# A change to a kernel

A Trainium2 kernel in raw Bass. Each change is traced through the code before it is run; then its result is given, and at the end why.

## The inputs

From the reference program:

~~~python
kernel_name = 'mk_adj_preln_d4_adj_256_5be0ea'
~~~

The reference program's inputs, by name, type and shape:

~~~text
x: float32 [4096, 256]
adj: int32 [4096, 4096]
L0_gnn_W: float32 [256, 256]
L0_gnn_a: float32 [4, 128]
L1_gnn_W: float32 [256, 256]
L1_gnn_a: float32 [512, 1]
L2_gnn_weights: float32 [4, 256, 64]
L2_gnn_biases: float32 [4, 64]
L2_gnn_phis: float32 [4, 128, 1]
L3_gnn_Wq: float32 [256, 256]
L3_gnn_bq: float32 [256]
L3_gnn_Wk: float32 [256, 256]
L3_gnn_bk: float32 [256]
L3_gnn_Wv: float32 [256, 256]
L3_gnn_bv: float32 [256]
~~~

## The kernel

This version passes the check below. Parts that the changes do not touch are left out, as marked.

~~~python
import concourse.bass as bass
from concourse import mybir
from contextlib import ExitStack
F32 = mybir.dt.float32
BF16 = mybir.dt.bfloat16
FP8 = mybir.dt.float8e4
I32 = mybir.dt.int32
I16 = mybir.dt.int16
ALU = mybir.AluOpType
ACT = mybir.ActivationFunctionType
AX = mybir.AxisListType.X
P = 128
N = 4096
D = 256
T = N // P
SLOTS = 24
KT = 10
EC = KT * P
# ... lines 19 to 21 left out
HC = 6
# ... lines 23 to 29 left out
LOW = 2 * (3 * D + 8) + (3 * D + 8) + 4 * 264 + 2 * D + 4 * P
class Layer:
    def __init__(self, n, heads, slope, big):
        self.n, self.heads, self.slope, self.big = n, heads, slope, big
        self.hd = D // heads
# ... lines 35 to 38 left out
def wide(ap, axis, n):
    a = ap.unsqueeze(axis)
    shape = list(a.shape)
    shape[axis] = n
    return a.to_broadcast(shape)
class Steps:
    def __init__(self, sem):
        self.sem, self.n = sem, 0
# ... lines 47 to 73 left out
class Dense:
    def __init__(self, nc, ctx, own, io):
        self.io = io
        sem = lambda n: ctx.enter_context(nc.semaphore("g_" + n))
# ... lines 78 to 80 left out
        sb = lambda n, s, d=F32: own.enter_context(nc.sbuf_tensor("d_" + n, s, d))
        dr = lambda n, s: nc.dram_tensor("d_" + n, s, F32).ap()
# ... lines 83 to 94 left out
        self.wx = sb("wx", [P, 2, 3 * D])
# ... lines 96 to 99 left out
        self.hT = sb("hT", [P, 2, P])
# ... lines 101 to 106 left out
        self.vd, self.hd = dr("vd", [N, D]), dr("hd", [N, D])
# ... lines 108 to 143 left out
    def scalar(self, e):
# ... lines 145 to 149 left out
        ld, so, v0, a0 = 0, 1, 0, 0
        for L in LAYERS:
# ... lines 152 to 155 left out
            with e.Fori(0, T) as i:
# ... lines 157 to 165 left out
                else:
                    H = L.heads
# ... lines 168 to 173 left out
            ld, so, v0, a0 = ld + T, so + ns * T, v0 + nv * T, a0 + T
# ... lines 175 to 179 left out
            with e.Fori(0, T) as i:
# ... lines 181 to 193 left out
                for h in range(L.heads):
                    at = v0 + self.mask_steps(L) + hv * h
# ... lines 196 to 208 left out
            ld, so, v0, a0 = ld + al * T, so + T, v0 + av * T, a0 + aa * T
    def vector(self, e):
        st, x, h, pr, y = self.st, self.x, self.h, self.pr, self.y
        c16, a16, mk, wx, bx, ab = self.c16, self.a16, self.mk, self.wx, self.bx, self.ab
        ps = self.ps
        ld, v0, a0, p0 = 0, 0, 0, 0
        for L in LAYERS:
            H, hd = L.heads, L.hd
# ... lines 217 to 264 left out
            ld, v0, a0, p0 = ld + T, v0 + nv * T, a0 + T, p0 + np * T
# ... lines 266 to 331 left out
            ld, v0, a0, p0 = ld + al * T, v0 + av * T, a0 + aa * T, p0 + ap * T
    def tensor(self, e):
        ps, c16, a16 = self.ps, self.c16, self.a16
        v0, a0, p0 = 0, 0, 0
        e.wait_ge(self.made, 5)
        ld = 0
        for L in LAYERS:
            H, hd = L.heads, L.hd
# ... lines 340 to 342 left out
            with e.Fori(0, T) as i:
                e.wait_ge(self.vec, i * nv + (v0 + 6))
# ... lines 345 to 347 left out
                e.wait_ge(self.vec, i * nv + (v0 + 7))
# ... lines 349 to 355 left out
                if L.n == 3:
                    e.wait_ge(self.vec, i * nv + (v0 + 9))
                    for j in range(2):
                        for k in range(2):
                            at = D * j + P * k
                            m = e.transpose(ps[j % 2 + 3][:, P * k:P * k + P], self.pr[:, at:at + P], self.ident[:])
                        m.then_inc(self.mat)
            ld, v0, a0, p0 = ld + T, v0 + nv * T, a0 + T, p0 + np * T
            e.wait_ge(self.v_load, 16 * (5 if L.n == 3 else L.n + 1))
            av, ap, aa, al = self.attend_steps(L)
            with e.Fori(0, T) as i:
                if L.n == 3:
                    for g in range(8):
                        e.wait_ge(self.vec, i * av + (v0 + (1 if g < 2 else g)))
                        for k in range(4):
                            at = 512 * g + P * k
# ... lines 372 to 375 left out
                for h in range(H):
# ... lines 377 to 387 left out
                    for g in range(8):
                        e.wait_ge(self.vec, i * av + (v + 2 + max(0, g - 1)))
                        for k in range(4):
                            at = 512 * g + P * k
# ... lines 392 to 400 left out
            ld, v0, a0, p0 = ld + al * T, v0 + av * T, a0 + aa * T, p0 + ap * T
class Sparse:
    def __init__(self, nc, ctx, io, ps):
        self.io, self.ps = io, ps
        sem = lambda n: ctx.enter_context(nc.semaphore("s_" + n))
        two = lambda n: [sem(n + "0"), sem(n + "1")]
        self.v = sem("v")
        self.vs = Steps(self.v)
        self.made, self.copied = sem("made"), sem("copied")
        self.adj_in, self.x_in = [sem(f"adj{n}") for n in range(4)], [sem(f"x{n}") for n in range(8)]
        self.w_in, self.w_ok, self.bs_in, self.bs_ok = sem("w_in"), sem("w_ok"), sem("bs_in"), sem("bs_ok")
        self.gw_in, self.squared, self.normsq, self.rooted_w = sem("gw_in"), sem("sq"), sem("nsq"), sem("rw")
        self.shifted_w, self.conv, self.keyed = sem("sw"), sem("conv"), sem("keyed")
        self.piled, self.worded, self.found = sem("piled"), sem("worded"), sem("found")
        self.lists, self.lists_out, self.ruled, self.offset = sem("lists"), sem("lists_out"), sem("ruled"), sem("off")
        self.voted, self.votes, self.flagged, self.flag = sem("voted"), sem("votes"), sem("flagged"), sem("flag")
        self.iotas, self.begun, self.signed, self.spanned = sem("iotas"), sem("begun"), sem("signed"), sem("spanned")
        self.split, self.rowed, self.taken, self.listed = sem("split"), sem("rowed"), sem("taken"), sem("listed")
        self.rel_t, self.irt_ok, self.seg_ok, self.seg_in = sem("rel_t"), sem("irt"), sem("seg_ok"), sem("seg_in")
        self.var_ok, self.rooted, self.normed = sem("var"), sem("rooted"), sem("normed")
        self.hidden, self.turned, self.hT_ok = sem("hidden"), sem("turned"), sem("hT")
        self.projected, self.tabbed, self.tab_out, self.si_ok = sem("proj"), sem("tabbed"), two("tab"), sem("si")
        self.q_proj, self.q0_ok, self.r_ok, self.q1_ok = sem("q_proj"), sem("q0"), sem("r"), sem("q1")
        self.q2_ok, self.q_st, self.q_in, self.q_exp, self.q_mul = sem("q2"), sem("q_st"), two("q_in"), sem("qe"), sem("qm")
        self.gat, self.d0_in = [sem(f"gat{n}") for n in range(8)], two("d0")
        self.expanded, self.raw_ok, self.dotted = sem("expanded"), sem("raw"), sem("dotted")
        self.turned_raw, self.shifted, self.back, self.p_ok = sem("traw"), sem("shifted"), sem("back"), sem("p")
# ... lines 428 to 439 stand in the diff
        self.xs = sb("xs", [P, T, D])
        self.ST = sb("ST", [P, T, EC], FP8)
        ji = sb("ji", [P, T * SLOTS])
        self.lst = ji[:].rearrange("p (t s) -> p t s", t=T)
        self.irel, self.idx = (ji[:, T * KT * n:T * KT * (n + 1)].rearrange("p (t k) -> p t k", t=T) for n in range(2))
        self.idx = self.idx.bitcast(I32)
        self.bs, self.onesb = sb("bs", [3, 3 * D], BF16), sb("onesb", [3, P], BF16)
        self.stat = sb("stat", [P, 64])
        self.deg = sb("deg", [P, T])
        self.si3 = sb("si", [P, T, 3, 4], BF16)
# ... lines 450 to 455 stand in the diff
        self.small = early[:, 480:736].rearrange("p (s t) -> p s t", s=8)
        with ExitStack() as tables:
            s2 = lambda n, s, d=F32: sb(n, s, d, tables)
            self.wx, self.bx = s2("wx", [P, 2, 3 * D + 8]), s2("bx", [1, 3 * D + 8])
            self.tb = s2("tb", [P, 4 * 264])
# ... lines 461 to 463 left out
            with ExitStack() as own:
                s2 = lambda n, s, d=F32: sb(n, s, d, own)
# ... lines 466 to 478 left out
            with ExitStack() as own:
                s2 = lambda n, s, d=F32: sb(n, s, d, own)
# ... lines 481 to 486 left out
                self.sgn = u[:, EC:2 * EC].bitcast(BF16).rearrange("p (b n) -> p b n", b=2)
                self.rl = u[:, 2 * EC:2 * EC + T * 26].rearrange("p (t s) -> p t s", t=T)
                self.eq = u[:, 2 * EC + T * 26:2 * EC + T * 26 + 960].rearrange("p (c s) -> p c s", c=40)
                self.irt, self.seg = u[0:T, 0:EC], u[0:T, EC:EC + FW]
                self.segb = u[0:T, EC + FW:EC + FW + FW // 2].bitcast(BF16)
# ... lines 492 to 506 stand in the diff
        size = KT * L.row
        at = (0 if L.n == 3 else LOW) + t % L.ring * size
        return self.gb[:, at:at + n * size].rearrange("p (t k w) -> p t k w", t=n, k=KT)
    def landed(self, L, t):
        return 16 * KT * ((12 + t // L.ring if L.n == 3 else 4 * L.n + t // 8) + 1)
    def stored(self, l, m):
        return 16 * (8 * l + m // 2 + 1)
    def pcols(self, L):
        return slice(D - 4, D) if L.n == 3 else slice(D, D + L.heads)
    def pair_p(self, L, n):
        return self.rows(L, 2 * n, 2)[:, :, :, self.pcols(L)].rearrange("p t k h -> p k t h")
    def tile_p(self, L, t):
        return self.rows(L, t)[:, 0, :, self.pcols(L)]
    def out_bank(self, L, t):
# ... lines 521 to 528 stand in the diff
        ab = self.tmp[:, 0, :].rearrange("p (s n) -> p s n", s=2)
        for out, src in weight_loads(L, self.io, self.wx, self.bx, ab):
            self.sp_dma(e, out, src, self.w_in)
# ... lines 532 to 561 left out
    def sp_d0(self, e, L, n):
        b, H, G = n % 2, L.heads, 16 * L.n + n
        if G >= 2:
            e.wait_ge(self.shifted, G - 1)
        for half in range(2):
# ... lines 567 to 578 stand in the diff
    def sp_layer(self, e, L, lo, hi):
        if lo == 0:
# ... lines 581 to 584 left out
            if L.n == 1:
                e.wait_ge(self.sym_ok, 1)
                self.sp_dma(e, self.sym_d, self.sym_i(), self.sym)
            if L.n == 2:
                e.wait_ge(self.bs_ok, 1)
                self.sp_dma(e, self.bs[1:2, :], self.bias_part(1), self.bs_in)
# ... lines 591 to 599 stand in the diff
            if L.n == 2 and n > 1:
                self.sp_q_store(e, n - 2)
# ... lines 602 to 607 stand in the diff
        if hi == 16:
            if L.n == 2:
# ... lines 610 to 650 left out
    def gp_gather(self, e, L, t):
# ... lines 652 to 656 left out
        if t >= L.ring:
            e.wait_ge(self.agg, 3 * (T * L.n + t - L.ring + 1))
# ... lines 659 to 661 left out
    def gp_layer(self, e, L, lo, hi):
        if lo == 0:
# ... lines 664 to 667 left out
            if L.n == 3:
                e.wait_ge(self.q_proj, T)
# ... lines 670 to 673 left out
    def act_look(self, e):
        e.wait_ge(self.made, 3)
        e.activation(self.onesb[:], self.ones[0:3, :], ACT.Copy).then_inc(self.copied)
        e.activation(self.identb[:], self.ident[:], ACT.Copy).then_inc(self.copied)
        e.wait_ge(self.shifted_w, 1)
        e.activation(self.bits[:, 0:8], self.bits_i[:].bitcast(F32), ACT.Copy).then_inc(self.copied)
        e.activation(self.bits[:, 8:9], self.ones[:, 0:1], ACT.Copy).then_inc(self.copied)
        e.wait_ge(self.made, 8)
        e.activation(self.wrow[:], self.wrow_f[:].rearrange("p r w -> p (r w)"), ACT.Copy).then_inc(self.copied)
        for q in range(32):
# ... lines 684 to 687 left out
            e.activation(self.a8[:, q % 2], self.adj[:, r], ACT.Copy, saturate=False).then_inc(self.conv)
# ... lines 689 to 701 left out
            if q == 19:
# ... lines 703 to 706 left out
                e.activation(w[0:1, 0, :], self.bank(5)[0:1, :], ACT.Sqrt, scale=256.0).then_inc(self.rooted_w)
# ... lines 708 to 710 left out
    def act_keys(self, e, s):
# ... lines 712 to 715 left out
        e.activation(self.keys[:, s % 2].rearrange("p j (r w) -> p j r w", w=8), words[:, :, :, 0:8],
                     ACT.Copy).then_inc(self.keyed)
        e.activation(self.piles[:, s % 2], words[:, :, :, 8], ACT.Copy).then_inc(self.keyed)
    def act_hidden4(self, e, m):
# ... lines 720 to 722 left out
        for j in range(2):
            t = 2 * m + j
            e.activation(self.hb[:, j, :], self.xs[:, t, :], ACT.Relu, bias=st[:, 44 + t % 4:45 + t % 4],
                         scale=st[:, 40 + t % 4:41 + t % 4]).then_inc(self.hidden)
# ... lines 727 to 734 left out
    def act_root(self, e, l, m):
        st = self.stat
        e.wait_ge(self.var_ok, 16 * l - 8 + m + 1)
        e.activation(st[:, 18:20], st[:, 16:18], ACT.Sqrt).then_inc(self.rooted)
    def act_hidden(self, e, l, m):
        st = self.stat
        e.wait_ge(self.normed, 16 * l - 8 + m + 1)
        if l == 1:
            if m >= 2:
                e.wait_ge(self.tab_out[m % 2], self.stored(1, m - 2))
                e.wait_ge(self.si_ok, 16 + m - 1)
        else:
            e.wait_ge(self.turned, 16 * l + m)
        for j in range(2):
            t = 2 * m + j
            h = self.tbt[:, t % 4, 0:D] if l == 1 else self.hb[:, j, :]
            e.activation(h, self.xs[:, t, :], ACT.Relu, bias=st[:, 22 + j:23 + j],
                         scale=st[:, 20 + j:21 + j]).then_inc(self.hidden)
# ... lines 753 to 758 stand in the diff
        H = L.heads
        cols = D + 2 * H
        if l == 3:
            for j in range(2):
                t = 2 * m + j
                kv = self.tb[:, 512 * j:512 * j + 512]
                e.wait_ge(self.projected, T * 3 + t + 1)
                e.wait_ge(self.tab_out[j], 16 * (24 + t // 2))
                e.activation(kv, self.bank(7), ACT.Copy).then_inc(self.tabbed)
# ... lines 768 to 777 stand in the diff
            e.wait_ge(self.si_ok, 16 * l + m - 1)
        for j in range(2):
            t = 2 * m + j
            e.wait_ge(self.projected, T * l + t + 1)
            if l == 1:
                e.activation(self.hw(m)[:, j, :], self.bank(7, 0, D), ACT.Copy)
                e.activation(self.tbt[:, t % 4, D:cols], self.bank(7, D, 2 * H), ACT.Copy).then_inc(self.tabbed)
            else:
                e.activation(self.tbt[:, t % 4, 0:cols], self.bank(7, 0, cols), ACT.Copy).then_inc(self.tabbed)
        e.wait_ge(self.tabbed, T * l + 2 * m + 2)
# ... lines 788 to 818 stand in the diff
        e.wait_ge(self.dotted, 10 * (n + 1))
        for s in range(2):
            m = e.activation(twice[:, :, s, :], raw[:, 4 * s:4 * s + HC, :], ACT.Copy)
        m.then_inc(self.raw_ok)
    def act_exp(self, e, L, n):
# ... lines 824 to 838 stand in the diff
            if L.n == 3:
# ... lines 840 to 882 stand in the diff
        if L.n == 3:
            b = bx[0:1, 0:3 * D]
            e.tensor_copy(self.bs[0:1, :], b).then_inc(self.v)
            e.wait_ge(self.v, vs.up())
            e.tensor_tensor(b, b, self.bs[0:1, :], ALU.subtract).then_inc(self.v)
# ... lines 888 to 890 left out
            e.tensor_tensor(b, b, self.bias_part(1), ALU.subtract).then_inc(self.v)
# ... lines 892 to 896 left out
        for s in (1, 0):
            dst = D + (H if s == 0 else 0)
            e.tensor_tensor(prod, wx[:, :, 0:D], wide(ab[:, s, :], 1, 2), ALU.mult).then_inc(self.v)
# ... lines 900 to 903 left out
            if L.n == 2:
                e.tensor_tensor(prod[0:1, 0, :], bx[0:1, 0:D], ab[0:1, s, :], ALU.mult).then_inc(self.v)
# ... lines 906 to 909 left out
        e.nop().then_inc(self.w_ok)
# ... lines 911 to 925 left out
    def vec_norm(self, e, l, m):
# ... lines 927 to 932 left out
        e.scalar_tensor_tensor(st[:, 22:24], mv[:, :, 0], -1.0, st[:, 20:22], ALU.mult, ALU.mult).then_inc(self.normed)
    def vec_si(self, e, l, m):
        L, vs = LAYERS[l], self.vs
        H, a = L.heads, 2 * (m % 2)
        src = self.tbt[:, a:a + 2, D + H:D + 2 * H]
        si = [self.si3[:, 2 * m:2 * m + 2, n, 0:H] for n in range(3)]
        r = self.sr[:, 0:2 * H].rearrange("p (j h) -> p j h", j=2)
        e.wait_ge(self.tabbed, T * l + 2 * m + 2)
        e.tensor_copy(si[0], src).then_inc(self.v)
        e.wait_ge(self.v, vs.up())
        e.tensor_tensor(r, src, si[0], ALU.subtract).then_inc(self.v)
        e.wait_ge(self.v, vs.up())
        e.tensor_copy(si[1], r).then_inc(self.v)
        e.wait_ge(self.v, vs.up())
        if l == 1:
            x = self.xs[:, 2 * m:2 * m + 2, :]
            e.tensor_tensor(x, x, self.hw(m), ALU.add)
# ... lines 950 to 960 stand in the diff
        e.wait_ge(self.v, self.vs.up())
        e.tensor_scalar(self.bits_i[:], self.bits_i[:], 23, None, ALU.logical_shift_left).then_inc(self.shifted_w)
# ... lines 963 to 977 left out
    def vec_norm4(self, e, s):
# ... lines 979 to 994 left out
        e.scalar_tensor_tensor(st[:, 44:48], mv[:, :, 0], -1.0, st[:, 40:44], ALU.mult, ALU.mult).then_inc(self.normed)
    def vec_largest(self, e, to, values):
        vs, at = self.vs, [0] * 4
        for step in range(5):
            for j in range(4):
                if step:
                    e.wait_ge(self.v, at[j])
                a = 4 * step
                if step % 2 == 0:
                    e.max(to[:, j, a:a + 8], values[:, j, :]).then_inc(self.v)
                else:
                    e.match_replace(values[:, j, :], to[:, j, a - 4:a + 4], values[:, j, :], 0.0).then_inc(self.v)
# ... lines 1007 to 1012 left out
    def vec_decode(self, e, s):
# ... lines 1014 to 1025 left out
        e.tensor_scalar(base, wf, 16.0, -134.0, ALU.mult, ALU.add).then_inc(self.v)
        vs.up()
        e.tensor_tensor(rest, K, wf, ALU.subtract).then_inc(self.v)
        e.wait_ge(self.v, vs.up())
        for i in range(DEEP):
# ... lines 1031 to 1033 left out
            if i < DEEP - 1:
                e.tensor_tensor(rest3, rest3, top[:, :, i, :], ALU.subtract).then_inc(self.v)
# ... lines 1036 to 1038 left out
        e.tensor_tensor(top[:], exp[:], wide(base.rearrange("p (j n) -> p j n", j=4), 2, DEEP), ALU.add).then_inc(self.v)
        e.wait_ge(self.v, vs.up())
        e.scalar_tensor_tensor(self.cand[:].rearrange("p j c -> p (j c)"), all_(exp[:]), 0.0, all_(top[:]), ALU.is_gt,
                               ALU.mult).then_inc(self.v)
# ... lines 1043 to 1148 left out
        vs, H, G = self.vs, L.heads, 16 * L.n + n
# ... lines 1150 to 1171 left out
    def vec_dots(self, e, t):
        L = LAYERS[3]
# ... lines 1174 to 1176 left out
        g4 = self.rows(L, t)
        e.wait_ge(self.gat[t % L.ring], self.landed(L, t))
        for c in range(6):
            x = 5 * t + c
            part = lambda x: self.tmp[:, x % 3, :].rearrange("p (k d) -> p k d", k=2)
            if c < 5:
# ... lines 1183 to 1185 left out
                e.tensor_tensor(part(x), self.bank((0, 6)[x % 2]).rearrange("p (k d) -> p k d", k=2),
                                g4[:, 0, 2 * c:2 * c + 2, 0:D], ALU.mult).then_inc(self.q_mul)
# ... lines 1188 to 1191 left out
    def vec_shift(self, e, L, n):
        vs, H, G, b = self.vs, L.heads, 16 * L.n + n, n % 2
# ... lines 1194 to 1203 left out
        e.tensor_tensor(F, pc, F, ALU.subtract).then_inc(self.shifted)
    def vec_mutual(self, e, n):
        vs, L = self.vs, LAYERS[0]
# ... lines 1207 to 1215 left out
        e.tensor_tensor(met, theirs, wide(own, 2, SLOTS), ALU.is_equal).then_inc(self.v)
# ... lines 1217 to 1219 left out
        e.scalar_tensor_tensor(hit, hit, -1.0, irel, ALU.add, ALU.mult).then_inc(self.v)
# ... lines 1221 to 1225 left out
    def vec_symmetric(self, e):
        e.wait_ge(self.v, self.vs.n)
        e.reduce_sum(self.missed[:, 16:17], self.missed[:, 0:16], AX).then_inc(self.missed_ok)
# ... lines 1229 to 1242 stand in the diff
        x, y, em = self.xs[:, t, :], self.y, self.em
        rc = self.rc[:, t % 2, 0:H]
        e.wait_ge(self.agg, 3 * g + 3)
        e.reciprocal(rc, op).then_inc(self.v)
        e.wait_ge(self.v, vs.up())
        if L.n == 1:
            e.scalar_tensor_tensor(x, ov, rc, x, ALU.mult, ALU.add).then_inc(self.evac)
            e.wait_ge(self.evac, g + 1)
            return
        e.tensor_tensor(y[:].rearrange("p (h d) -> p h d", h=H), ov.rearrange("p (h d) -> p h d", h=H),
# ... lines 1253 to 1263 stand in the diff
    def vec_layer(self, e, L, lo, hi):
        l = L.n + 1
# ... lines 1266 to 1279 left out
        for n in range(lo, hi):
# ... lines 1281 to 1283 left out
            if L.n == 3:
# ... lines 1285 to 1290 left out
                if n < 14:
                    self.vec_dots(e, 2 * n + 4)
# ... lines 1293 to 1300 stand in the diff
                self.vec_scores(e, L, n + 1)
            self.vec_finish(e, L, 2 * n)
# ... lines 1303 to 1305 left out
                if L.n == 0:
                    self.vec_mutual(e, n + 1)
# ... lines 1308 to 1320 stand in the diff
                if L.n == 0:
# ... lines 1322 to 1328 stand in the diff
                    self.vec_r(e, m)
                    self.vec_q2(e, m)
                else:
                    self.vec_si(e, l, m)
    def pe_look(self, e):
# ... lines 1334 to 1361 left out
        e.matmul(self.bank(0, T, T), self.ones[:], self.deg[:], start=True, stop=True).then_inc(self.offset)
# ... lines 1363 to 1385 left out
    def pe_hidden(self, e, l, m):
        e.wait_ge(self.hidden, T * l + 2 * m + 2)
        e.wait_ge(self.hT_ok, 16 * l + m)
        for j in range(2):
            h = self.tbt[:, (2 * m + j) % 4, 0:D] if l == 1 else self.hb[:, j, :]
            for k in range(2):
                x = e.transpose(self.bank(6, D * j + P * k, P), h[:, P * k:P * k + P], self.ident[:])
        x.then_inc(self.turned)
    def pe_project(self, e, l, m):
        cols = D + 2 * LAYERS[l].heads
        e.wait_ge(self.hT_ok, 16 * l + m + 1)
        if m == 0:
            if l == 3:
                e.wait_ge(self.bs_in, 32)
            else:
                e.wait_ge(self.w_ok, l + 1)
        for j in range(2):
            t = 2 * m + j
            e.wait_ge(self.tabbed, T * l + t)
            a, b = (D, 3 * D) if l == 3 else (0, cols)
            o = self.bank(7, 0, b - a)
            for k in range(2):
                x = e.matmul(o, self.hT[:, j, k, :], self.wx[:, k, a:b], start=(k == 0), stop=(k == 1 and l < 2))
            if l == 2:
                x = e.matmul(o, self.ones[0:1, :], self.bx[0:1, a:b], start=False, stop=True)
# ... lines 1411 to 1423 stand in the diff
        e.wait_ge(self.si_ok, 16 * L.n + n + 1)
        for t in range(2):
            for k in range(KT):
# ... lines 1427 to 1442 left out
    def pe_turn(self, e, L, n):
        H, G = L.heads, 16 * L.n + n
# ... lines 1445 to 1447 left out
        e.wait_ge(self.p_ok, 2 * G)
# ... lines 1449 to 1451 left out
    def pe_turn_back(self, e, L, n):
        H, G = L.heads, 16 * L.n + n
        pt, F = self.bank(2, 0, HC * 4 * H), self.F[0:4 * H, :]
        e.wait_ge(self.shifted, G + 1)
        for k in range(HC):
# ... lines 1457 to 1474 stand in the diff
        if L.n == 1:
# ... lines 1476 to 1486 stand in the diff
        l = L.n + 1
        if lo == 0:
            if L.n == 1:
                e.wait_ge(self.missed_ok, 1)
                e.matmul(self.bank(2, 0, 1)[0:1, :], self.missed[:, 16:17], self.ones[:, 0:1], start=True,
                         stop=True).then_inc(self.met_sum)
                e.wait_ge(self.sym_ok, 1)
            if L.n == 3:
                e.wait_ge(self.tabbed, 4 * T)
                e.wait_ge(self.r_ok, 16)
# ... lines 1497 to 1505 left out
        for n in range(lo, hi):
            U = 3 * (T * L.n + 2 * n)
# ... lines 1508 to 1513 left out
            if 0 < n < 15:
                self.pe_hidden(e, l, n - 1)
            if n < 14:
                self.pe_turn(e, L, n + 1)
            self.pe_tile(e, L, U + 3)
            if n < 14:
# ... lines 1520 to 1544 stand in the diff
        if n < 15:
            if n < 14:
# ... lines 1547 to 1553 left out
SPLIT = 4
def program(nc, x, adj, W0, a0, W1, a1, weights, biases, phis, Wq, bq, Wk, bk, Wv, bv, out):
    io = dict(x=x, adj=adj, W0=W0, a0=a0, W1=W1, a1=a1, weights=weights, biases=biases, phis=phis,
              Wq=Wq, bq=bq, Wk=Wk, bk=bk, Wv=Wv, bv=bv, out=out)
    with ExitStack() as ctx:
# ... lines 1559 to 1562 left out
        halt = ctx.enter_context(nc.semaphore("halt"))
# ... lines 1564 to 1566 left out
        def chosen(e, sem, flag):
            e.wait_ge(sem, 16)
            return e.value_load(flag, min_val=0, max_val=1)
        @block.sync
        def _(e):
            s.sp_look(e)
            with e.If(chosen(e, s.flag, s.flag_d)):
                s.sp_edges(e)
                s.sp_layer(e, L0, 0, 16)
                s.sp_layer(e, L1, 0, SPLIT)
                with e.If(chosen(e, s.sym, s.sym_d)):
# ... lines 1578 to 1583 stand in the diff
            with e.If(chosen(e, s.flag, s.flag_d)):
                s.gp_edges(e)
                s.gp_layer(e, L0, 0, 16)
                s.gp_layer(e, L1, 0, SPLIT)
                with e.If(chosen(e, s.sym, s.sym_d)):
                    s.gp_layer(e, L1, SPLIT, 16)
                    s.gp_layer(e, L2, 0, 16)
                    s.gp_layer(e, L3, 0, 16)
                with e.Else():
# ... lines 1593 to 1603 stand in the diff
            s.act_look(e)
            with e.If(chosen(e, s.flag, s.flag_d)):
                s.act_edges(e)
                s.act_layer(e, L0, 0, 16)
                s.act_layer(e, L1, 0, SPLIT)
                with e.If(chosen(e, s.sym, s.sym_d)):
                    s.act_layer(e, L1, SPLIT, 16)
                    s.act_layer(e, L2, 0, 16)
                    s.act_layer(e, L3, 0, 16)
                with e.Else():
# ... lines 1614 to 1627 stand in the diff
            s.vec_look(e)
            with e.If(chosen(e, s.flag, s.flag_d)):
                s.vec_edges(e)
                s.vec_layer(e, L0, 0, 16)
                s.vec_layer(e, L1, 0, SPLIT)
                with e.If(chosen(e, s.sym, s.sym_d)):
                    s.vec_layer(e, L1, SPLIT, 16)
                    s.vec_layer(e, L2, 0, 16)
                    s.vec_layer(e, L3, 0, 16)
                with e.Else():
# ... lines 1638 to 1648 stand in the diff
            s.pe_look(e)
            with e.If(chosen(e, s.flag, s.flag_d)):
# ... lines 1651 to 1653 left out
                with e.If(chosen(e, s.sym, s.sym_d)):
                    s.pe_layer(e, L1, SPLIT, 16)
                    s.pe_layer(e, L2, 0, 16)
                    s.pe_layer(e, L3, 0, 16)
# ... lines 1658 to 1668 stand in the diff
def kernel(**inputs):
    import numpy as _np
# ... lines 1671 to 1683 left out
~~~

## The check

Each version is built for the chip and then run in the instruction-level simulator with its race detector on. The run must end, and the outputs must be finite and agree with the reference within bounds. A version can fail by a data race, a semaphore race, a deadlock, NaN or inf, wrong values, a read of memory that it has not written, or a refusal by the build. The simulator fills memory that was never written with NaN and refuses most reads of bytes that still belong to an earlier tile. The race detector takes semaphore waits and drains, with what follows from them, as order. Queue order serves between TensorE's matmuls and transposes, except in the row-tile case below; on another engine it does not order a compute instruction's write after an earlier compute instruction's read, whatever the distance. It also counts as data races, when nothing orders them, two engines on one PSUM bank and 32-partition quadrant, reads included; two matmuls from different row tiles of one tiling mode into one bank and quadrant; and two Pool instructions in which different Q7 cores both read or both write the same 16 partitions, the cores being counted from each operand's start partition. A wait on an engine's compute instruction covers its earlier compute instructions. Most reads of SBUF or PSUM bytes last written under another tensor's name are refused, padding included.

## Change 1, to the kernel above

~~~diff
--- before.py
+++ after.py
@@ -428,12 +428,14 @@
         self.ones_ok, self.weighed, self.staged, self.S_ok, self.agg = (sem(n) for n in ("one", "wei", "sta", "S", "agg"))
         self.evac, self.x_new, self.ex_in, self.ex_out = sem("evac"), sem("x_new"), sem("ex_in"), sem("ex_out")
         self.missed_ok, self.met_sum, self.sym_ok, self.sym = sem("missed"), sem("met"), sem("sym_ok"), sem("sym")
+        self.S_io = [sem(f"S_io{n}") for n in range(4)]
         self.out = sem("out")
         dr = lambda n, s, d=F32: nc.dram_tensor("s_" + n, s, d).ap()
         self.flag_d, self.sym_d = dr("flag", [1, 1], I32), dr("sym", [1, 1], I32)
         self.seg_d = dr("segments", [T, FW], BF16)
         self.tab_d = [dr(f"tab{L.n}", [N, L.row]) for L in LAYERS]
         self.q_d = dr("q", [N, 3 * D], BF16)
+        self.S_d = dr("onehot", [T, P, EC])
         def sb(n, s, d=F32, c=ctx):
             return c.enter_context(nc.sbuf_tensor("s_" + n, s, d))
         self.ident, self.ones, self.identb = sb("ident", [P, P]), sb("ones", [P, P]), sb("identb", [P, P], BF16)
@@ -450,6 +452,8 @@
         self.sr = sb("sr", [P, 8])
         self.tmp = sb("tmp", [P, 3, 512])
         self.qs = sb("qs", [P, 2, 3 * D], BF16)
+        self.qr = self.tmp[:, 0, :].rearrange("p (j d) -> p j d", j=2)
+        self.em = self.tmp[:, 0, 0:D]
         early = self.qs[:].rearrange("p b n -> p (b n)").bitcast(F32)
         self.lst16 = early[:, 0:T * SLOTS // 2]
         self.met = self.qs[:].rearrange("p b n -> p (b n)")[:, 0:20 * SLOTS]
@@ -492,15 +496,14 @@
         with ExitStack() as own:
             s2 = lambda n, s, d=F32: sb(n, s, d, own)
             self.gb = s2("gb", [P, LOW + RING * KT * LAYERS[0].row])
-            self.S = s2("S", [P, 2, 4, P])
+            self.S = s2("S", [P, 4, 4, P])
             self.F = s2("F", [16, HE])
             self.d0 = s2("d0", [16, 2, HW], BF16)
             self.pw = s2("pw", [P, 2, 20])
             self.sc, self.sc2 = s2("sc", [P, 80]), s2("sc2", [P, 96])
-            self.y, self.em = s2("y", [P, D]), s2("em", [P, D])
+            self.y = s2("y", [P, D])
             self.rc = s2("rc", [P, 2, 4])
             self.own, self.hit, self.missed = s2("own", [P, 2, 20]), s2("hit", [P, 20]), s2("missed", [P, 18])
-            self.qr = s2("qr", [P, 2, D])
     def bank(self, b, a=0, n=512):
         return self.ps[:, 512 * b + a:512 * b + a + n]
     def rows(self, L, t, n=1):
@@ -521,8 +524,11 @@
         w = 260 if L.n == 3 else D + L.heads
         o = self.bank(4 + t % 2, 0, w)
         return (o, o[:, 4:260], o[:, 0:4]) if L.n == 3 else (o, o[:, 0:D], o[:, D:w])
-    def stage_bank(self, L, U):
-        return {0: (0, 1), 1: (0, 1), 2: (1, 1), 3: (1, 7)}[L.n][U % 2]
+    def p_bank(self, L):
+        return self.bank({0: 0, 2: 1, 3: 1}[L.n], 0, KT * 2 * L.heads).rearrange("p (k t h) -> p k t h", k=KT, t=2)
+    def many(self, U):
+        u = U % 3
+        return min(4, KT - 4 * u), 4 * u
     def sp_dma(self, e, out, src, sem):
         e.dma_start(out, src, allow_slow_non_contiguous=True).then_inc(sem, 16)
     def sp_weights(self, e, L):
@@ -567,12 +573,26 @@
             self.sp_dma(e, self.d0[half * 2 * H:(half + 1) * 2 * H, b, :],
                         wide(self.seg_d[2 * n:2 * n + 2, 512 * half:512 * half + HW], 1, H), self.d0_in[b])
     def sp_q_load(self, e, t):
+        e.wait_ge(self.q_st, 16 * 16 if t < 2 else 16 * (t // 2 + 1))
         if t >= 2:
             e.wait_ge(self.q_exp, 5 * (t - 1))
         self.sp_dma(e, self.qs[:, t % 2, :], self.q_d[P * t:P * t + P, :], self.q_in[t % 2])
     def sp_q_store(self, e, m):
         e.wait_ge(self.q2_ok, m + 1)
         self.sp_dma(e, self.q_d.rearrange("(t p) d -> p t d", p=P)[:, 2 * m:2 * m + 2, :], self.qs[:], self.q_st)
+    def S_part(self, U):
+        many, k = self.many(U)
+        return (self.S[:, U % 4, 0:many, :].rearrange("p i n -> p (i n)"),
+                self.S_d[U // 3 % T, :, P * k:P * (k + many)])
+    def sp_S_store(self, e, U):
+        here, there = self.S_part(U)
+        e.wait_ge(self.S_ok, U + 1)
+        self.sp_dma(e, there, here, self.S_io[U % 4])
+    def sp_S_load(self, e, U):
+        here, there = self.S_part(U)
+        e.wait_ge(self.S_io[U % 4], 16 * (U // 4))
+        e.wait_ge(self.agg, U - 3)
+        self.sp_dma(e, here, there, self.S_io[U % 4])
     def sp_out(self, e, t):
         e.wait_ge(self.x_new, 64 + t + 1)
         self.sp_dma(e, self.io["out"][P * t:P * t + P, :], self.xs[:, t, :], self.out)
@@ -591,9 +611,11 @@
                 e.wait_ge(self.bs_ok, 2)
                 self.sp_dma(e, self.bs[2:3, :], self.bias_part(2), self.bs_in)
             if L.n == 3:
-                e.wait_ge(self.q_st, 16 * 16)
                 for t in range(3):
                     self.sp_q_load(e, t)
+            if L.n:
+                for U in range(96 * L.n, 96 * L.n + 4):
+                    self.sp_S_load(e, U)
         for n in range(lo, hi):
             if n < 15:
                 self.sp_d0(e, L, n + 1)
@@ -602,6 +624,12 @@
             if L.n == 3:
                 for t in range(2 * n + 3, min(2 * n + 5, T)):
                     self.sp_q_load(e, t)
+            for U in range(96 * L.n + 6 * n, 96 * L.n + 6 * n + 6):
+                if L.n == 0:
+                    self.sp_S_store(e, U)
+                elif U + 4 < 96 * (L.n + 1):
+                    self.sp_S_load(e, U + 4)
+            if L.n == 3:
                 if n:
                     self.sp_out(e, 2 * n - 2)
                     self.sp_out(e, 2 * n - 1)
@@ -753,6 +781,8 @@
     def act_turned(self, e, l, m):
         e.wait_ge(self.turned, 16 * l + m + 1)
         e.wait_ge(self.projected, T * l + 2 * m)
+        if l == 3:
+            e.wait_ge(self.q_proj, 2 * m)
         e.activation(self.hT[:].rearrange("p j k m -> p (j k m)"), self.bank(6), ACT.Copy).then_inc(self.hT_ok)
     def act_rows(self, e, l, m):
         L = LAYERS[l]
@@ -768,10 +798,6 @@
                 e.wait_ge(self.tabbed, T * 3 + t + 1)
                 e.dma_start(self.tab_d[3][P * t:P * t + P, :], kv, allow_slow_non_contiguous=True
                             ).then_inc(self.tab_out[j], 16)
-            e.wait_ge(self.q_proj, 2 * m + 2)
-            e.wait_ge(self.q_st, 16 * m)
-            e.activation(self.qs[:, :, 0:D], self.bank(0).rearrange("p (j d) -> p j d", j=2), ACT.Copy,
-                         scale=0.125).then_inc(self.q0_ok)
             return
         if l != 1 and m >= 2:
             e.wait_ge(self.tab_out[m % 2], self.stored(l, m - 2))
@@ -788,31 +814,36 @@
         a = 2 * (m % 2)
         e.dma_start(self.tab_d[l].rearrange("(t p) d -> p t d", p=P)[:, 2 * m:2 * m + 2, 0:D + H],
                     self.tbt[:, a:a + 2, 0:D + H], allow_slow_non_contiguous=True).then_inc(self.tab_out[m % 2], 16)
+    def act_q0(self, e, m):
+        e.wait_ge(self.q_proj, 2 * m + 2)
+        e.wait_ge(self.q_st, 16 * m)
+        e.activation(self.qs[:, :, 0:D], self.bank(0).rearrange("p (j d) -> p j d", j=2), ACT.Copy,
+                     scale=0.125).then_inc(self.q0_ok)
     def hw(self, m):
         return self.tmp[:, 1 + m % 2, :].rearrange("p (j d) -> p j d", j=2)
     def act_q1(self, e, m):
         e.wait_ge(self.r_ok, m + 1)
-        e.activation(self.qs[:, :, D:2 * D], self.qr[:], ACT.Copy).then_inc(self.q1_ok)
+        e.activation(self.qs[:, :, D:2 * D], self.qr, ACT.Copy).then_inc(self.q1_ok)
     def act_stage(self, e, L, t):
-        for u in range(3):
-            U = 3 * (T * L.n + t) + u
-            z, many, bk = U % 2, min(4, KT - 4 * u), self.stage_bank(L, U)
-            e.wait_ge(self.staged, U + 1)
-            if U >= 2:
-                e.wait_ge(self.agg, U - 1)
-            if L.n == 1:
+        for U in range(3 * (T * L.n + t), 3 * (T * L.n + t) + 3):
+            z, (many, k) = U % 4, self.many(U)
+            if L.n == 0:
+                e.wait_ge(self.staged, U + 1)
+                if U >= 4:
+                    e.wait_ge(self.agg, U - 3)
+                    e.wait_ge(self.S_io[z], 16 * (U // 4))
+                e.activation(self.S_part(U)[0], self.bank(1, 0, P * many), ACT.Copy).then_inc(self.S_ok)
+            else:
+                e.wait_ge(self.S_io[z], 16 * (U // 4 + 1))
                 e.wait_ge(self.p_ok, 2 * (16 + t // 2 + 1))
                 for i in range(many):
-                    o = (4 * u + i) * 2 + t % 2
-                    m = e.activation(self.S[:, z, i, :], self.bank(bk, P * i, P), ACT.Copy,
+                    o = (k + i) * 2 + t % 2
+                    m = e.activation(self.S[:, z, i, :], self.S[:, z, i, :], ACT.Copy,
                                      scale=self.pw[:, t // 2 % 2, o:o + 1])
                 m.then_inc(self.S_ok)
-            else:
-                e.activation(self.S[:, z, 0:many, :].rearrange("p i n -> p (i n)"), self.bank(bk, 0, P * many),
-                             ACT.Copy).then_inc(self.S_ok)
     def act_exp_elu(self, e, t):
         e.wait_ge(self.ex_in, t + 1)
-        e.activation(self.em[:], self.em[:], ACT.Exp).then_inc(self.ex_out)
+        e.activation(self.em, self.em, ACT.Exp).then_inc(self.ex_out)
     def act_double(self, e, n):
         raw = self.sc[:].rearrange("p (k n) -> p k n", k=KT)
         twice = self.sc2[:].rearrange("p (k s n) -> p k s n", k=HC, s=2)
@@ -824,15 +855,26 @@
         H, G = L.heads, 16 * L.n + n
         pt = self.bank(2, 0, HC * 4 * H).rearrange("p (k s t h) -> p k s t h", k=HC, s=2, t=2)
         e.wait_ge(self.back, G + 1)
+        if L.n == 1:
+            to = self.pw[:, n % 2, :].rearrange("p (k t h) -> p k t h", k=KT, t=2)
+            for s in range(2):
+                e.activation(to[:, 5 * s:5 * s + 5], pt[:, s:s + 5, s], ACT.Exp).then_inc(self.p_ok)
+            return
+        to = self.p_bank(L)
+        if n:
+            e.wait_ge(self.weighed, 96 * max(L.n - 1, 0) + 6 * n)
+        e.activation(to[:, 0:5], pt[:, 0:5, 0], ACT.Exp)
+        e.activation(to[:, 5:10], pt[:, 1:6, 1], ACT.Exp).then_inc(self.p_ok)
         if L.n == 3:
             for t in range(2):
                 to = self.tile_p(L, 2 * n + t)
                 e.activation(to[:, 0:5], pt[:, 0:5, 0, t], ACT.Exp)
-                e.activation(to[:, 5:10], pt[:, 1:6, 1, t], ACT.Exp).then_inc(self.p_ok)
-            return
-        to = self.pw[:, n % 2, :].rearrange("p (k t h) -> p k t h", k=KT, t=2) if L.n == 1 else self.pair_p(L, n)
-        for s in range(2):
-            e.activation(to[:, 5 * s:5 * s + 5], pt[:, s:s + 5, s], ACT.Exp).then_inc(self.p_ok)
+                m = e.activation(to[:, 5:10], pt[:, 1:6, 1, t], ACT.Exp)
+        else:
+            to = self.pair_p(L, n)
+            e.activation(to[:, 0:5], pt[:, 0:5, 0], ACT.Exp)
+            m = e.activation(to[:, 5:10], pt[:, 1:6, 1], ACT.Exp)
+        m.then_inc(self.p_ok)
     def act_layer(self, e, L, lo, hi):
         l = L.n + 1
         if lo == 0:
@@ -840,43 +882,49 @@
                 self.act_double(e, 0)
             self.act_exp(e, L, 0)
         for n in range(lo, hi):
-            self.act_stage(e, L, 2 * n)
             if L.n == 3:
-                self.act_stage(e, L, 2 * n + 1)
                 if n < 15:
                     self.act_double(e, n + 1)
                     self.act_exp(e, L, n + 1)
                 continue
+            if L.n < 2:
+                self.act_stage(e, L, 2 * n)
             if L.n == 0:
                 self.act_exp_elu(e, 2 * n)
             if 0 < n < 15:
                 self.act_hidden(e, l, n - 1)
                 if L.n == 2 and n > 1:
                     self.act_q1(e, n - 2)
-            self.act_stage(e, L, 2 * n + 1)
+            if L.n < 2:
+                self.act_stage(e, L, 2 * n + 1)
             if 0 < n < 15:
                 self.act_turned(e, l, n - 1)
             if n < 14:
                 self.act_exp(e, L, n + 1)
             if L.n == 0:
                 self.act_exp_elu(e, 2 * n + 1)
+            self.act_root(e, l, n)
+            if 0 < n < 15:
+                self.act_rows(e, l, n - 1)
+                if L.n == 2:
+                    self.act_q0(e, n - 1)
             if n == 14:
-                self.act_rows(e, l, 13)
-            self.act_root(e, l, n)
-            if 0 < n < 14:
-                self.act_rows(e, l, n - 1)
-            if n == 14:
+                self.act_hidden(e, l, 14)
+                self.act_turned(e, l, 14)
+                self.act_rows(e, l, 14)
                 self.act_exp(e, L, 15)
                 if L.n == 2:
                     self.act_q1(e, 13)
-            if n >= 14:
-                self.act_hidden(e, l, n)
-                if L.n == 2 and n == 15:
+            if n == 15:
+                if L.n == 2:
+                    self.act_q0(e, 14)
+                self.act_hidden(e, l, 15)
+                self.act_turned(e, l, 15)
+                self.act_rows(e, l, 15)
+                if L.n == 2:
                     self.act_q1(e, 14)
-                self.act_turned(e, l, n)
-                self.act_rows(e, l, n)
-        if hi == 16 and L.n == 2:
-            self.act_q1(e, 15)
+                    self.act_q0(e, 15)
+                    self.act_q1(e, 15)
     def vec_weights(self, e, L):
         wx, bx, tmp, vs, H = self.wx, self.bx, self.tmp, self.vs, L.heads
         e.wait_ge(self.w_in, 16 * sum(LOADS[0:L.n + 1]))
@@ -950,11 +998,11 @@
         e.tensor_tensor(si[2], r, si[1], ALU.subtract).then_inc(self.si_ok)
     def vec_r(self, e, m):
         e.wait_ge(self.q0_ok, m + 1)
-        e.scalar_tensor_tensor(self.qr[:], self.bank(0).rearrange("p (j d) -> p j d", j=2), 0.125, self.qs[:, :, 0:D],
+        e.scalar_tensor_tensor(self.qr, self.bank(0).rearrange("p (j d) -> p j d", j=2), 0.125, self.qs[:, :, 0:D],
                                ALU.mult, ALU.subtract).then_inc(self.r_ok)
     def vec_q2(self, e, m):
         e.wait_ge(self.q1_ok, m + 1)
-        e.tensor_tensor(self.qs[:, :, 2 * D:3 * D], self.qr[:], self.qs[:, :, D:2 * D], ALU.subtract).then_inc(self.q2_ok)
+        e.tensor_tensor(self.qs[:, :, 2 * D:3 * D], self.qr, self.qs[:, :, D:2 * D], ALU.subtract).then_inc(self.q2_ok)
     def vec_look(self, e):
         e.wait_ge(self.made, 7)
         e.tensor_copy(self.bits_i[:], self.bits_f[:]).then_inc(self.v)
@@ -1229,14 +1277,14 @@
         e.wait_ge(self.met_sum, 1)
         e.tensor_scalar(self.sym_i(), self.bank(2, 0, 1)[0:1, :], 0.0, None, ALU.is_equal).then_inc(self.sym_ok)
     def vec_weigh(self, e, L, t):
-        H, v0, at = L.heads, D if L.n == 3 else 0, self.pcols(L)
+        H, v0 = L.heads, D if L.n == 3 else 0
         g4 = self.rows(L, t)
         vv = g4[:, 0, :, v0:v0 + D].rearrange("p k (h d) -> p k h d", h=H)
-        e.wait_ge(self.p_ok, 2 * (16 * L.n + t // 2 + 1))
+        p = self.p_bank(L)[:, :, t % 2, :]
+        e.wait_ge(self.p_ok, 2 * (16 * L.n + t // 2) + 1)
         for u in range(3):
             k0, k1 = 4 * u, min(4 * u + 4, KT)
-            e.tensor_tensor(vv[:, k0:k1], vv[:, k0:k1], wide(g4[:, 0, k0:k1, at], 3, L.hd),
-                            ALU.mult).then_inc(self.weighed)
+            e.tensor_tensor(vv[:, k0:k1], vv[:, k0:k1], wide(p[:, k0:k1, :], 3, L.hd), ALU.mult).then_inc(self.weighed)
     def vec_finish(self, e, L, t):
         vs, H, g = self.vs, L.heads, T * L.n + t
         _, ov, op = self.out_bank(L, t)
@@ -1253,11 +1301,11 @@
                         wide(rc, 2, L.hd), ALU.mult).then_inc(self.evac)
         e.wait_ge(self.evac, g + 1)
         if L.n == 0:
-            e.tensor_scalar(em[:], y[:], 0.0, None, ALU.min).then_inc(self.ex_in)
+            e.tensor_scalar(em, y[:], 0.0, None, ALU.min).then_inc(self.ex_in)
             e.scalar_tensor_tensor(x, y[:], 0.0, x, ALU.max, ALU.add).then_inc(self.v)
             e.wait_ge(self.v, vs.up())
             e.wait_ge(self.ex_out, t + 1)
-            e.scalar_tensor_tensor(x, em[:], -1.0, x, ALU.add, ALU.add).then_inc(self.x_new)
+            e.scalar_tensor_tensor(x, em, -1.0, x, ALU.add, ALU.add).then_inc(self.x_new)
         else:
             e.tensor_tensor(x, x, y[:], ALU.add).then_inc(self.x_new)
         e.wait_ge(self.x_new, T * max(L.n - 1, 0) + t + 1)
@@ -1293,8 +1341,8 @@
                 continue
             if 0 < n < 15:
                 self.vec_norm(e, l, n - 1)
-            if n == 15 and L.n < 2:
-                self.vec_si(e, l, 13)
+            if n == 15:
+                self.vec_q2(e, 13) if L.n == 2 else self.vec_si(e, l, 13)
             if 1 < n < 15 and L.n == 2:
                 self.vec_r(e, n - 2)
             if n < 14:
@@ -1308,13 +1356,10 @@
             self.vec_finish(e, L, 2 * n + 1)
             self.vec_stats(e, 2 * n + 1)
             self.vec_var(e, l, n)
-            if 1 < n < 15:
-                if L.n == 2:
-                    self.vec_q2(e, n - 2)
-                else:
-                    self.vec_si(e, l, n - 2)
             if n >= 14:
                 self.vec_norm(e, l, n)
+            if 1 < n < 15:
+                self.vec_q2(e, n - 2) if L.n == 2 else self.vec_si(e, l, n - 2)
             if n == 14:
                 self.vec_scores(e, L, 15)
                 self.vec_shift(e, L, 15)
@@ -1322,7 +1367,6 @@
                     self.vec_mutual(e, 15)
                 if L.n == 2:
                     self.vec_r(e, 13)
-                    self.vec_q2(e, 13)
         if hi == 16 and L.n < 3:
             for m in (14, 15):
                 if L.n == 2:
@@ -1411,13 +1455,13 @@
             if l == 3:
                 x = e.matmul(o, self.onesb[:], self.bs[:, a:b], start=False, stop=True)
             x.then_inc(self.projected)
-            if l == 3:
-                if j == 0:
-                    e.wait_ge(self.r_ok, m)
-                o = self.bank(0, D * j, D)
-                for k in range(2):
-                    e.matmul(o, self.hT[:, j, k, :], self.wx[:, k, 0:D], start=(k == 0), stop=False)
-                e.matmul(o, self.onesb[:], self.bs[:, 0:D], start=False, stop=True).then_inc(self.q_proj)
+    def pe_q(self, e, m):
+        e.wait_ge(self.r_ok, m)
+        for j in range(2):
+            o = self.bank(0, D * j, D)
+            for k in range(2):
+                e.matmul(o, self.hT[:, j, k, :], self.wx[:, k, 0:D], start=(k == 0), stop=False)
+            e.matmul(o, self.onesb[:], self.bs[:, 0:D], start=False, stop=True).then_inc(self.q_proj)
     def pe_expand(self, e, L, n):
         H = L.heads
         sx = self.bank(3, 0, 3 * KT * 2 * H)
@@ -1457,18 +1501,16 @@
             m = e.transpose(pt[:, 4 * k * H:4 * (k + 1) * H], F[:, P * k:P * k + P], self.ident[0:4 * H, 0:4 * H])
         m.then_inc(self.back)
     def pe_stage(self, e, L, U):
-        t, u = U // 3 % T, U % 3
-        bk = self.stage_bank(L, U)
-        last = U if L.n == 2 else U - 1
-        if last > 0:
-            e.wait_ge(self.S_ok, last)
-        for i in range(min(4, KT - 4 * u)):
-            k = 4 * u + i
-            m = e.matmul(self.bank(bk, P * i, P), self.ST[:, t, P * k:P * k + P], self.identb[:], start=True, stop=True)
+        t, (many, k) = U // 3 % T, self.many(U)
+        if U:
+            e.wait_ge(self.S_ok, U)
+        for i in range(many):
+            a = P * (k + i)
+            m = e.matmul(self.bank(1, P * i, P), self.ST[:, t, a:a + P], self.identb[:], start=True, stop=True)
         m.then_inc(self.staged)
     def pe_add(self, e, L, U):
-        t, u, z = U // 3 % T, U % 3, U % 2
-        g = U // 3
+        t, u, z = U // 3 % T, U % 3, U % 4
+        g, (many, k0) = U // 3, self.many(U)
         o, _, _ = self.out_bank(L, t)
         lo = D - 4 if L.n == 3 else 0
         g4 = self.rows(L, t)
@@ -1476,11 +1518,15 @@
             e.wait_ge(self.ones_ok, t // 2 + 1)
         else:
             e.wait_ge(self.weighed, 96 * max(L.n - 1, 0) + 3 * t + u + 1)
-        e.wait_ge(self.S_ok, U + 1)
+            e.wait_ge(self.p_ok, 2 * (g // 2 + 1))
+        if L.n < 2:
+            e.wait_ge(self.S_ok, U + 1)
+        else:
+            e.wait_ge(self.S_io[z], 16 * (U // 4 + 1))
         if u == 0 and g >= 2:
             e.wait_ge(self.evac, g - 1)
-        for i in range(min(4, KT - 4 * u)):
-            k = 4 * u + i
+        for i in range(many):
+            k = k0 + i
             m = e.matmul(o, self.S[:, z, i, :], g4[:, 0, k, lo:lo + o.shape[1]], start=(k == 0), stop=(k == KT - 1))
         m.then_inc(self.agg)
     def pe_layer(self, e, L, lo, hi):
@@ -1520,25 +1566,30 @@
                 self.pe_turn_back(e, L, n + 1)
             if 0 < n < 15:
                 self.pe_project(e, l, n - 1)
+                if L.n == 2:
+                    self.pe_q(e, n - 1)
             if n == 14:
                 self.pe_turn(e, L, 15)
+                self.pe_hidden(e, l, 14)
+                self.pe_project(e, l, 14)
                 self.pe_turn_back(e, L, 15)
-            if n >= 14:
-                self.pe_hidden(e, l, n)
-                self.pe_project(e, l, n)
+            if n == 15:
+                if L.n == 2:
+                    self.pe_q(e, 14)
+                self.pe_hidden(e, l, 15)
+                self.pe_project(e, l, 15)
+                if L.n == 2:
+                    self.pe_q(e, 15)
     def pe_tile(self, e, L, U):
-        self.pe_stage(e, L, U)
-        self.pe_stage(e, L, U + 1)
-        self.pe_add(e, L, U)
-        self.pe_stage(e, L, U + 2)
-        self.pe_add(e, L, U + 1)
-        self.pe_add(e, L, U + 2)
+        for i in range(3):
+            if L.n == 0 and i == 0:
+                self.pe_stage(e, L, U)
+            if L.n == 0 and i < 2:
+                self.pe_stage(e, L, U + i + 1)
+            self.pe_add(e, L, U + i)
     def pe_last_group(self, e, L, n, U):
         x = 5 * (2 * n + 3)
-        self.pe_stage(e, L, U)
         for i in range(6):
-            if i < 5:
-                self.pe_stage(e, L, U + i + 1)
             self.pe_add(e, L, U + i)
             if 1 <= i <= 3 and n < 15:
                 self.pe_expand_q(e, x + 1 + i)
@@ -1578,6 +1629,12 @@
                     s.sp_layer(e, L1, SPLIT, 16)
                     s.sp_layer(e, L2, 0, 16)
                     s.sp_layer(e, L3, 0, 16)
+                with e.Else():
+                    for U in range(96 + 6 * SPLIT, 96 + 6 * SPLIT + 4):
+                        e.wait_ge(s.S_io[U % 4], 16 * (U // 4 + 1))
+                    e.nop().then_inc(halt)
+            with e.Else():
+                e.nop().then_inc(halt)
         @block.gpsimd
         def _(e):
             s.gp_look(e)
@@ -1593,11 +1650,11 @@
                     for t in range(2 * SPLIT, 2 * SPLIT + 8):
                         e.wait_ge(s.gat[t % 8], s.landed(L1, t))
                     e.nop().then_inc(halt)
-                    e.wait_ge(halt, 4)
+                    e.wait_ge(halt, 5)
                     general.gpsimd(e)
             with e.Else():
                 e.nop().then_inc(halt)
-                e.wait_ge(halt, 4)
+                e.wait_ge(halt, 5)
                 general.gpsimd(e)
         @block.scalar
         def _(e):
@@ -1614,14 +1671,14 @@
                     for m in (SPLIT - 3, SPLIT - 2):
                         e.wait_ge(s.tab_out[m % 2], s.stored(2, m))
                     e.nop().then_inc(halt)
-                    e.wait_ge(halt, 4)
+                    e.wait_ge(halt, 5)
                     general.scalar(e)
             with e.Else():
                 for m in (14, 15):
                     e.wait_ge(s.tab_out[m % 2], s.stored(0, m))
                 e.wait_ge(s.lists_out, 16)
                 e.nop().then_inc(halt)
-                e.wait_ge(halt, 4)
+                e.wait_ge(halt, 5)
                 general.scalar(e)
         @block.vector
         def _(e):
@@ -1638,11 +1695,11 @@
                     e.wait_ge(s.normed, 24 + SPLIT - 1)
                     e.wait_ge(s.var_ok, 24 + SPLIT)
                     e.nop().then_inc(halt)
-                    e.wait_ge(halt, 4)
+                    e.wait_ge(halt, 5)
                     general.vector(e)
             with e.Else():
                 e.nop().then_inc(halt)
-                e.wait_ge(halt, 4)
+                e.wait_ge(halt, 5)
                 general.vector(e)
         @block.tensor
         def _(e):
@@ -1658,11 +1715,11 @@
                 with e.Else():
                     e.wait_ge(s.projected, 2 * T + 2 * SPLIT - 2)
                     e.nop().then_inc(halt)
-                    e.wait_ge(halt, 4)
+                    e.wait_ge(halt, 5)
                     general.tensor(e)
             with e.Else():
                 e.nop().then_inc(halt)
-                e.wait_ge(halt, 4)
+                e.wait_ge(halt, 5)
                 general.tensor(e)
 _INS = ["x", "adj", "L0_gnn_W", "L0_gnn_a", "L1_gnn_W", "L1_gnn_a", "L2_gnn_weights", "L2_gnn_biases", "L2_gnn_phis",
         "L3_gnn_Wq", "L3_gnn_bq", "L3_gnn_Wk", "L3_gnn_bk", "L3_gnn_Wv", "L3_gnn_bv"]
~~~

### Trace

1. Hunks in order.
- Semaphores and DRAM: adds `S_io[0..3]` and `S_d` [T, P, EC] in F32.
- Aliases: `qr` and `em` become views of `tmp[:, 0]`.
- SBUF: `S` grows from 2 to 4 slots; the separate `em` and `qr` tensors go.
- `stage_bank` goes; `p_bank` (bank 0 in layer 0, bank 1 in layers 2 and 3) and `many` arrive.
- SP: `sp_q_load` gains a `q_st` wait; `sp_S_store` and `sp_S_load` are new. `sp_layer` loads four parts at each layer start, then stores (L0) or loads `U + 4` (L1 to L3) in each iteration.
- ACT: `act_turned` gains a `q_proj` wait; `act_q0` is split out; `act_stage` copies PSUM to S in L0 and scales S in place in L1; `act_exp` writes `p_bank` first and the rows second; the `act_layer` order changes.
- Vector: `vec_weigh` reads `p_bank`; `vec_q2` and `vec_si` move.
- PE: `pe_q` is split out; staging happens only in L0; `pe_add` waits on `S_io` in L2 and L3.
- `program`: SP joins `halt`, 4 becoming 5.

2. Slots and semaphores of S. A layer has 96 parts, and 96 % 4 = 0, so part U keeps its slot and semaphore in every layer. In L0 store U adds 16 to `S_io[U % 4]`; 24 stores give 384. Load 96 waits for 16 * 24 = 384, so the stores on its semaphore have landed, including U = 0, which wrote the DRAM bytes it reads. Does one semaphore ever carry two DMAs in flight? Load U first waits for `16 * (U // 4)`, the full count of everything earlier on it. The Trainium skill's DMA page says that only the full 16 means landed and warns about shared semaphores; this wait keeps that rule. Closed.

3. Slot reuse. Load U waits for `agg` >= U-3, which is part U-4 consumed. In L0 ACT waits for `agg` >= U-3 and for the earlier store's `S_io` before overwriting. In L1 the in-place scale waits for `S_io` 16*(U//4+1), PE then waits for `S_ok` U+1, and the next load waits for `agg`. Ordered.

4. PSUM `p_bank`. ACT writes pair n after `weighed` >= 96*max(L-1,0)+6n, so the Vector reads of pair n-1 are finished. Vector waits for `p_ok` >= 2G+1, the first increment, placed after both writes. Pair 0 of L3: `back` follows `shifted`, issued on Vector after all of L2's weighing, and a wait covers that engine's earlier instructions. In L0 staging uses bank 1 and p uses bank 0; PE restages part U only after `S_ok` >= U. No collision found.

5. `tmp[:, 0]` aliases. Can `qr` overwrite bias data still being sent to `bs`? `pe_project` at l == 3, m == 0 waits for `bs_in` 32, then `pe_q`, `q0_ok` and `vec_r` follow, so the DMA has ended. In L3, `vec_dots` writes the same bytes after expansions of q rows, which were loaded after `q_st` 256, which follows the last `q2_ok`. The wait inside `sp_weights` that guards `em` is among the left-out lines, so that edge is not settled. For space, S adds 4096 bytes per partition and the two removals return 3072, a growth of 1 KiB; the total cannot be formed.

6. SP order in L0. Iteration n: `sp_d0(n + 1)`, then stores 6n to 6n+5, each waiting for `S_ok` U+1. ACT at U needs store U-4, already issued earlier in the same queue. `sp_d0(n + 1)` waits only for `shifted` n. Progress holds. In L1 the only items before the loads in an iteration are `sp_d0`; loads run to 6n+9 and the consumer follows. Progress holds.

7. SP order in L2. The loop body reads: `sp_d0`; then the unchanged `if L.n == 2 and n > 1: self.sp_q_store(e, n - 2)`; then the new loop with `self.sp_S_load(e, U + 4)`. Does the store's wait depend on a load behind it?
- Loads at layer start: parts 192 to 195.
- n = 0: U = 192 to 197 loads 196 to 201. n = 1: U = 198 to 203 loads 202 to 207.
- n = 2: `sp_q_store(e, 0)` runs first and waits for `q2_ok` >= 1. Parts 208 to 213 come only after it.

8. Who raises `q2_ok` to 1? `vec_q2(e, 0)`. In `vec_layer` it is called by `if 1 < n < 15: self.vec_q2(e, n - 2) if L.n == 2 ...`, at n = 2. That line comes after `self.vec_finish(e, L, 2 * n + 1)`, here tile 5. `vec_finish` waits `e.wait_ge(self.agg, 3 * g + 3)` with g = 64 + 5 = 69, so `agg` >= 210, which is parts up to 209 added.

9. Who adds part 208? `pe_tile(e, L, U + 3)` at n = 2 has U = 3 * (64 + 4) = 204, so it adds 207, 208 and 209. `pe_add` of 208 in L2 waits `e.wait_ge(self.S_io[z], 16 * (U // 4 + 1))`: z = 0, value 16 * 53 = 848. Semaphore 0 has by then the DMAs up to part 204, giving 16 * 52 = 832. The 53rd is the load of 208.

10. The ring: SP waits for `q2_ok` 1 before loading 208; Vector waits for `agg` 210 before `vec_q2(0)`; PE waits for the load of 208 before it can raise `agg` to 209. Could another call raise `q2_ok` earlier? The visible calls cover m = 0 to 12 at n = 2 to 14, m = 13 at n = 15, and 14 and 15 at the end. Each m has one call, so an extra hidden one would overcount. Could another queue issue these loads? `sp_S_load` is called only in `sp_layer`. No escape is visible. A four-slot lead reaches part 6n+3 at the start of iteration n, two short of 6n+5.

11. Remaining places. At n = 14 and 15, ACT order `act_q0(13)`, `act_hidden(14)`, `act_exp(15)`, `act_q1(13)` matches Vector's `vec_r(13)` and `vec_q2(13)`, and `pe_q(14)` needs only `r_ok` 14. No cycle there. The halt count of 5 agrees with one increment each from SP, Pool, ACT, Vector and PE.

12. Weighing. The ring of steps 7 to 10 does not depend on timing: whenever the sparse path with a symmetric result runs into L2, it stops at n = 2. The left-out `em` ordering is only possible and unproved. The forecast is a deadlock, avoided only if the run leaves for the dense path before L2.

Verdict before the run: it deadlocks (chance of passing: 5 in 100).

### Result

The version deadlocked.

~~~text
DeadlockException: Deadlock detected!
simulate(): machine quiescent with 33 timeline(s) still parked — deadlock:
  core 0 I-12946: parked on SemWait { wait: SyncWait { sync_type: semaphore, id: 200, ant_name: Some("s_agg"), wait_mode: sem_ge_imm, wait_value: Some(210), wait_reg: None }, receive_overhead_ns: 7 }
  core 0 I-23182: parked on SemWait { wait: SyncWait { sync_type: semaphore, id: 209, ant_name: Some("s_S_io0"), wait_mode: sem_ge_imm, wait_value: Some(848), wait_reg: None }, receive_overhead_ns: 29 }
[cut]
~~~

## Trying a fix

Steps 7 to 10 found it. The message's `s_agg` 210 fits Vector's `vec_finish` for tile 5; `s_S_io0` 848 fits `pe_add` of part 208. The message is cut before SP. `sp_q_store(e, n - 2)` must follow its iteration's `sp_S_load` calls.

~~~diff
--- before.py
+++ after.py
@@ -620,6 +620,4 @@
             if n < 15:
                 self.sp_d0(e, L, n + 1)
-            if L.n == 2 and n > 1:
-                self.sp_q_store(e, n - 2)
             if L.n == 3:
                 for t in range(2 * n + 3, min(2 * n + 5, T)):
@@ -630,4 +628,6 @@
                 elif U + 4 < 96 * (L.n + 1):
                     self.sp_S_load(e, U + 4)
+            if L.n == 2 and n > 1:
+                self.sp_q_store(e, n - 2)
             if L.n == 3:
                 if n:
~~~

At n = 2 SP now loads through part 213, whose `agg` wait is 210, before it waits for `q2_ok`; PE can finish 209 and Vector can reach `vec_q2(0)`. `act_q0(1)` still gets `q_st` 16. Counts and space stay unchanged. In L3, `sp_q_load` needs expansions that precede the add of part 6n+2, with 6n+3 already loaded. A fault first reached late in L2 or in L3 remains the main risk. Chance of passing: 80 in 100.

The patched version passed the check.

The run confirms that the moved store cures the ring; the patched version was not run on a chip. "must follow its iteration's `sp_S_load` calls" is too strong: at n = 2 only the loads of parts 208 and 209 have to precede the wait, so the store is queued later than the ring requires. The four-slot ring and every load are kept. The patch only moves the two lines of the store, so the pass rests on the move and the original change together. The try's remark on layer 3 rests partly on left-out lines, since the body of `pe_expand_q` and its earlier calls are not printed.

## Why change 1 failed

The rule is in the code: SP's waits stand in one in-order queue, so a wait there must not depend on a transfer queued behind it. The same store line stands in the kernel before the change, where PE built its one-hot parts itself in `pe_stage` and no part queued behind the store. A chip would hang too; not run there.

The trace in hindsight. The trace reached the real cause. Steps 7 to 10 decided it, and their numbers recount. Two statements outside the ring are false. Step 1 has four loads at each layer start, but `if L.n:` leaves layer 0 out. Step 5 puts a wait that guards `em` in left-out lines of `sp_weights`, but that body is printed from `ab =` through its DMAs with no wait before them, so a guard can only stand ahead of the call, and the call is in left-out lines. The patched version passed with those lines unchanged, so the detector found no race there. Step 4 rested partly on left-out lines, since the place of layer 3's first shift in Vector's order is not printed. Step 12's "avoided only if the run leaves for the dense path before L2" did not occur: part 208 lies in layer 2, which the failing run reached. The trace named no second fault, and the patched version's run showed none.

To carry over. When a change gives a queue loads that other engines depend on, check each wait ahead of them in that queue, old or new: what raises its semaphore must not need, directly or through other engines, a load still queued behind it.
